# A change to a kernel

A Trainium2 kernel in Tile. Each change is traced through the code before it is run; then its result is given, and at the end why.

## The inputs

From the reference program:

~~~python
kernel_name = 'mk_sandwich_d1_jaxref_r4_72d827'
_drawn_inputs = setup_inputs
def setup_inputs(seed: int=0):
    np.random.seed(seed)
    _w = jnp.asarray
    def _L0_attn_setup():
        import jax, jax.numpy as jnp
        import numpy as np
        D_MODEL = 256
        NUM_HEADS = 16
        D_H = D_MODEL // NUM_HEADS
        BATCH, SEQ = (4, 512)
        key = jax.random.key(seed)
        kx, kq, kk, kv, ko = jax.random.split(key, 5)
        sigma = (2.0 / (D_MODEL + D_MODEL)) ** 0.5
        def trunc(k):
            return jax.random.truncated_normal(k, -3.0, 3.0, (D_MODEL, D_MODEL), dtype=jnp.float32) * sigma
        return {'x': jax.random.normal(kx, (BATCH, SEQ, D_MODEL), dtype=jnp.float32), 'Wq': trunc(kq), 'Wk': trunc(kk), 'Wv': trunc(kv), 'Wo': trunc(ko)}
    _L0_attn_in = _L0_attn_setup()
    def _L0_ffn_setup():
        import jax, jax.numpy as jnp
        import numpy as np
        ALPHA = 1.702
        LIMIT = 7.0
        TOP_K = 2
        key = jax.random.key(seed)
        ks = jax.random.split(key, 4)
        B, S, H, E, I = (2, 256, 256, 8, 512)
        return {'hidden_states': jax.random.normal(ks[0], (B, S, H), jnp.float32), 'router_weight': jax.random.normal(ks[1], (E, H), jnp.float32), 'router_bias': jnp.zeros((E,), jnp.float32), 'gate_up_proj': jax.random.normal(ks[2], (E, H, 2 * I), jnp.float32) * 0.02, 'gate_up_bias': jnp.zeros((E, 2 * I), jnp.float32), 'down_proj': jax.random.normal(ks[3], (E, I, H), jnp.float32) * 0.02, 'down_bias': jnp.zeros((E, H), jnp.float32)}
    _L0_ffn_in = _L0_ffn_setup()
    _d = {'L0_attn_x': _L0_attn_in['x'], 'L0_attn_Wq': _L0_attn_in['Wq'], 'L0_attn_Wk': _L0_attn_in['Wk'], 'L0_attn_Wv': _L0_attn_in['Wv'], 'L0_attn_Wo': _L0_attn_in['Wo'], 'L0_ffn_router_weight': _L0_ffn_in['router_weight'], 'L0_ffn_router_bias': _L0_ffn_in['router_bias'], 'L0_ffn_gate_up_proj': _L0_ffn_in['gate_up_proj'], 'L0_ffn_gate_up_bias': _L0_ffn_in['gate_up_bias'], 'L0_ffn_down_proj': _L0_ffn_in['down_proj'], 'L0_ffn_down_bias': _L0_ffn_in['down_bias']}
    _x0 = _d['L0_attn_x']
    _d['L0_attn_x'] = jax.random.normal(jax.random.fold_in(jax.random.key(seed), 1), (8, 1024, 256), dtype=_x0.dtype)
    del _x0
    return _d
def setup_inputs(seed=0):
    import zlib
    import numpy as np
    out = dict(_drawn_inputs(seed))
    spreads = {'L0_ffn_router_bias': (0.0, 0.486),
     'L0_ffn_gate_up_bias': (0.0, 0.1),
     'L0_ffn_down_bias': (0.0, 0.1)}
    factors = {}
    for name, (base, spread) in spreads.items():
        noise = np.random.default_rng([zlib.crc32(name.encode()), seed]).standard_normal(out[name].shape)
        drawn = base * np.exp(spread * noise) if base else spread * noise
        out[name] = jnp.asarray(drawn.astype(out[name].dtype))
    for name, factor in factors.items():
        out[name] = (out[name] * factor).astype(out[name].dtype)
    return out
~~~

## The kernel

This version passes the check below. Parts that the changes do not touch are left out, as marked.

~~~python
import itertools
from collections import deque
from contextlib import ExitStack
import concourse.bass as bass
import concourse.tile as tile
from concourse import mybir
from concourse.bass import ds, ts
from concourse.masks import make_identity
from concourse._compat import with_exitstack
F32 = mybir.dt.float32
AF = mybir.ActivationFunctionType
ALU = mybir.AluOpType
AX = mybir.AxisListType
PSUM = bass.MemoryType.PSUM
P = 128
# ... lines 16 to 19 left out
def piece(pe=0.0, dve=0.0, act=0.0, pool=0.0, after=0):
    return (pe, dve, act, pool), after
class Job:
    def __init__(self, gen, now):
        self.gen = gen
        self._next(now)
    def _next(self, now):
        got = next(self.gen, None)
        self.done = got is None
# ... lines 29 to 34 left out
    live = list(gens)
# ... lines 36 to 55 left out
):
    nc = tc.nc
    B, S, D = x.shape
    H = 16
    DH = D // H
    HS = 32
    HG = P // HS
    NG = H // HG
    VS = DH + 1
    KT = D // P
    NB = S // P
    QC = 512
    NC = S // QC
# ... lines 69 to 71 left out
    TB = 512
    NT = B * S // TB
    NTB = TB // P
    I32 = mybir.dt.int32
    TOPK = 2
    TS = 256
    TN = TS // P
    R = B * S + TS
# ... lines 80 to 82 left out
    NTILES = FULL + HALVES
# ... lines 84 to 91 left out
    small = ctx.enter_context(tc.tile_pool(name="small", bufs=4))
# ... lines 93 to 120 left out
    before = const.tile([P, P], F32, name="before")
# ... lines 122 to 144 left out
    wT = {
# ... lines 146 to 150 left out
    slots = const.tile([P, NT, TOPK, NTB], I32, name="slots")
# ... lines 152 to 154 left out
    routed = []
# ... lines 156 to 177 left out
    def load_x(b):
        xt = x_buffer(f"x_{b}")[:, : NB * D].rearrange("p (n d) -> p n d", n=NB)
        for t in range(NB // NTB):
            nc.sync.dma_start(out=xt[:, ts(t, NTB), :], in_=x_t[b * (NB // NTB) + t])
        return xt
    xs = {0: load_x(0)}
# ... lines 184 to 203 left out
    def loaded(ap, most, engine=mybir.EngineType.SP):
# ... lines 205 to 208 left out
    def slot_rows(at, n=TN):
        return xs_dram[ds(at, n * P), :].rearrange("(n p) d -> p n d", p=P)
    def blocks(i):
        return TN if i < FULL else 1
    def fill_tails():
# ... lines 214 to 217 left out
        for e in range(E):
            at = loaded(itail[0:1, e : e + 1], E * R)
            apart(nc.sync.dma_start(out=slot_rows(at), in_=zeros), "xs")
    LATE = 4
# ... lines 222 to 231 left out
    def table(nr):
        yield piece(dve=0.8)
# ... lines 234 to 237 left out
        most = taken
# ... lines 239 to 242 left out
        else:
            spare = tp.tile([P, KT, QC], F32, tag="aT0", name=f"spare_{nr}")
            most = spare[:, 1, 5 * NTILES - E : 5 * NTILES]
# ... lines 246 to 259 left out
        yield piece(dve=0.6)
        nf = tp.tile([P, NT + 1, E], F32, tag="nf", name=f"nf_{nr}")
        nc.vector.tensor_copy(nf, ni)
        yield piece(dve=0.7)
        if not first_ones:
            over = spare[:, 0, : NT * E].rearrange("p (r e) -> p r e", e=E)
# ... lines 266 to 284 left out
        yield piece(pe=0.6, dve=0.2, after=3 if first_ones else 5)
        ps = bank([P, 3], F32, name=f"segps_{nr}")
# ... lines 287 to 295 left out
        yield piece(pe=0.3, dve=0.9, after=2)
        ps = bank([P, 3], F32, name=f"firstps_{nr}")
# ... lines 298 to 314 left out
        at = tp.tile([P, 1], F32, tag="at", name=f"at_{nr}")
# ... lines 316 to 320 left out
        yield piece(dve=1.0)
# ... lines 322 to 328 left out
        if not first_ones:
            yield piece(dve=0.9)
            nc.vector.tensor_tensor(alone[:, 1:2], at, ends[:, 1:2], ALU.add)
            left = spare[:, 1, :NTILES]
# ... lines 333 to 340 left out
        yield piece(pe=0.5, dve=0.6, after=2 if first_ones else 5)
        ps = bank([P, 2, NTILES], F32, name=f"tabps_{nr}")
# ... lines 343 to 353 left out
            some = tp.tile([P, 1], F32, tag="some", name=f"some_{nr}")
# ... lines 355 to 431 left out
        yield piece(dve=0.2)
# ... lines 433 to 436 left out
        yield piece(pool=1.1, after=1)
# ... lines 438 to 453 left out
    tp = ctx.enter_context(tc.tile_pool(name="tables", bufs=1))
    ap2 = ctx.enter_context(tc.tile_pool(name="attn2", bufs=2))
    ps_b = ctx.enter_context(tc.tile_pool(name="ps_b", bufs=3, space=PSUM))
# ... lines 457 to 461 left out
    with ExitStack() as attn:
        ap0 = attn.enter_context(tc.tile_pool(name="attn0", bufs=1))
        ap1 = attn.enter_context(tc.tile_pool(name="attn1", bufs=1))
# ... lines 465 to 467 left out
        fourth.append(attn.enter_context(tc.tile_pool(name="ps_c", bufs=1, space=PSUM)))
        NU = 3
        vps, qPs, kPs = [], [], []
        uns, xnTs = {}, {}
        for i in range(2):
            vps.append(ap1.tile([P, NB, H * VS + HS - VS], F32, name=f"vpad{i}"))
        for i in range(NU):
            qPs.append(ap1.tile([P, S], F32, name=f"qP{i}"))
            kPs.append(ap1.tile([P, S], F32, name=f"kP{i}"))
        mxs = [ap1.tile([P, HG, NB, 3], F32, name=f"mx{i}") for i in range(2)]
        nm = ap1.tile([P, HS], F32, name="nm")
        def fill(i):
            in_order(nc.gpsimd.memset(qPs[i], 0.0))
            in_order(nc.gpsimd.memset(kPs[i], 1.0))
# ... lines 482 to 494 left out
        def begin():
# ... lines 496 to 513 left out
            xnTs[0] = ap0.tile([P, KT, S], F32, tag="xnT", name="xnT_0")
# ... lines 515 to 521 left out
            def apply(t, mv, rstd):
# ... lines 523 to 531 left out
                for n in range(NTB):
                    of = xt[:, t * NTB + n, :]
# ... lines 534 to 546 left out
            got = all_of(steps[0])
# ... lines 548 to 552 left out
            got = all_of(steps[1])
# ... lines 554 to 573 left out
        def others(wr):
# ... lines 575 to 587 left out
            ps = bank([P, KT, E], F32, name="rps")
            for kt in range(KT):
                nc.tensor.transpose(ps[:, kt, :], rwr[:, ts(kt, P)], ident[:E, :E])
# ... lines 591 to 598 left out
                out=bias_dram[:, :, : 2 * FT].rearrange("e p c -> p e c"), in_=bias
            )
            for e in range(E):
# ... lines 602 to 629 stand in the diff
                    vps[b % 2][:, ts(n2, 2), : H * VS].rearrange(
                        "p n (h c) -> p n h c", c=VS
                    )[:, :, :, :DH],
                    ps.rearrange("p n (h d) -> p n h d", d=DH),
                )
        def project_chunk(b, g2, name, c):
            ps = bank([P, QC], F32, name=f"pj{name}_{b}_{g2}_{c}")
            for kt in range(KT):
                nc.tensor.matmul(
                    ps, lhsT=wT[name][:, kt, ts(g2, P)], rhs=xnTs[b][:, kt, ts(c, QC)],
                    start=(kt == 0), stop=(kt == KT - 1),
                )
            nc.scalar.copy(uns[b, g2, name][:, ts(c, QC)], ps)
        def project(b, g2):
            for name in ("q", "k"):
                uns[b, g2, name] = ap0.tile(
# ... lines 646 to 652 stand in the diff
            row = qPs[u % NU].rearrange("(h r) (a n s) -> h r a n s", r=HS, n=TN, s=D)
            for a in range(S // (TN * D) if u >= NU else 0):
                nc.sync.dma_start(out=row[:, DH, a], in_=zeros[:HG, :, :D])
            for name, dsts in (("q", qPs), ("k", kPs)):
                for hh in range(HG):
                    nc.sync.dma_start(
                        out=dsts[u % NU][ds(hh * HS, DH), cols],
                        in_=uns[b, g // 2, name][ds((g % 2 * HG + hh) * DH, DH), cols],
                    )
        n = QC // P
# ... lines 663 to 688 stand in the diff
            mx = mxs[u % 2]
            edges = {}
            def rows():
                yield piece(dve=0.3)
                nc.vector.tensor_reduce(
                    nm.rearrange("p (h i) -> p h i", i=NB), mx, AX.X, ALU.max, negate=True,
# ... lines 695 to 697 left out
                for s in range(P // HS):
                    nc.vector.transpose(nmT[:, ts(s, HS)], nm[ts(s, HS), :])
                yield piece()
                for hh in range(HG):
# ... lines 702 to 707 left out
            left = [K + NB // 2]
            def counted_off():
                left[0] -= 1
                if not left[0]:
                    rows_of[u] = start(urgent, rows())
            def pair_of_heads(k, pair):
                kind, tiles = MAXIMA[k]
                ps = ps_a.tile([P, 2, QC], F32, tag="a", name=f"sa_{u}_{k}_{pair}")
                blocks = ps.rearrange("p h (b k) -> p h b k", k=P)
                heads = ts(pair, 2)
                def score(hh, part):
                    i, c, w = tiles[part]
                    at = sum(t[2] for t in tiles[:part])
                    r = ds((2 * pair + hh) * HS, HS)
                    nc.tensor.matmul(
                        ps[:, hh, ds(at, w)], lhsT=qP[r, ts(i, P)], rhs=kP[r, ds(c * QC, w)],
# ... lines 724 to 730 stand in the diff
                    i, c, w = tiles[0]
                    if kind == EDGE:
                        nc.vector.tensor_reduce(
                            mx[:, heads, i, 0:1], ps[:, :, : 3 * P], AX.X, ALU.max
                        )
                    elif kind == WHOLE:
                        nc.vector.tensor_reduce(mx[:, heads, i, 2:3], ps, AX.X, ALU.max)
                    elif w == P:
                        nc.vector.tensor_reduce(
                            mx[:, heads, tiles[1][0], 0:1], ps[:, :, P : 3 * P], AX.X, ALU.max
                        )
                    else:
                        nc.vector.tensor_reduce(
                            mx[:, heads, i : tiles[1][0] + 1 : n, 0], blocks[:, :, 0:4:2, :],
                            AX.X, ALU.max,
                        )
# ... lines 747 to 758 stand in the diff
                    edges[i] = ap2.tile([P, HG, 2, P], F32, tag="edge", name=f"edge_{u}_{i}")
                return edges[i]
            def masked_edges(i):
                d = edges.pop(i)
                yield piece(pool=1.25)
                in_order(nc.gpsimd.affine_select(
                    out=d, in_=d, compare_op=ALU.is_ge, fill=NEG,
# ... lines 766 to 776 stand in the diff
        def values_tiles(u):
            b, g = divmod(u, NG)
            qP, kP, vp = qPs[u % NU], kPs[u % NU], vps[b % 2]
            state = {}
            def pair_of_heads(k, pair, own):
                if k not in state:
                    state[k] = ptp.tile([P, HG, QC], F32, tag="pT", name=f"pT_{u}_{k}")
                pT = state[k]
                if own:
                    both = ps_a.tile([P, 2, QC], F32, tag="a", name=f"sb_{u}_{k}_{pair}")
                    banks = [both[:, hh, :] for hh in range(2)]
                else:
                    banks = [
                        bank([P, QC], F32, name=f"sb_{u}_{k}_{2 * pair + hh}") for hh in range(2)
                    ]
                def score(hh, at, j, q0, w):
                    r = ds((2 * pair + hh) * HS, HS)
                    nc.tensor.matmul(
                        banks[hh][:, ds(at, w)], lhsT=kP[r, ts(j, P)], rhs=qP[r, ds(q0, w)],
                        start=True, stop=True,
# ... lines 797 to 805 stand in the diff
                        nc.scalar.activation(pT[:, ts(pair, 2), :], both, AF.Exp)
                        return
                    for hh in range(2):
                        nc.scalar.activation(pT[:, 2 * pair + hh, :], banks[hh], AF.Exp)
                return scores, exps
            def masked(k):
                at = 0
                for _, j, q0, w in CELLS[k]:
                    if q0 == j * P:
                        d = state[k][:, :, ds(at, P)]
                        in_order(nc.gpsimd.affine_select(
                            out=d, in_=d, compare_op=ALU.is_ge, fill=0.0,
# ... lines 818 to 820 left out
            def weighted(part):
                base, width = PARTS[part]
                cells = []
                for k in range(K):
                    at = 0
# ... lines 826 to 831 left out
                for nth, (k, at, j, q0, w) in enumerate(cells):
                    for hh in range(HG):
                        nc.tensor.matmul(
                            av[ds(hh * HS, HS), ds(q0, w)],
                            lhsT=vp[:, j, ds((g * HG + hh) * VS, HS)],
                            rhs=state[k][:, hh, ds(at, w)],
# ... lines 838 to 840 left out
                for k in list(state):
                    if k < last or last == K - 1:
                        del state[k]
                def turned():
                    if not part:
                        while divided and not divided[-1][0]:
                            emit(urgent, divided[-1][1])
# ... lines 848 to 854 stand in the diff
                        mark[1] = start(urgent, normalize(u, chunks, avs_of[0], mark))
                return turned, (width, sum(w for *_, w in cells))
            return pair_of_heads, masked, weighted
        avs_of, divided, added = [None], [], set()
        aTs, finishes, turned_x = {}, [], set()
        def normalize(u, chunks, avs, mark):
            b, g = divmod(u, NG)
            for c in chunks:
                if (b, c) not in aTs:
                    pool, tag = (ap2, "aT") if b % 2 else (tp, f"aT{c}")
                    aTs[b, c] = pool.tile([P, KT, QC], F32, tag=tag, name=f"aT_{b}_{c}")
            yield piece(dve=0.25)
            nb = QC // HS
            ph = avs.rearrange("p (c s r) -> p c s r", c=NC, r=HS)[
                :, chunks[0] : chunks[-1] + 1
            ]
            rec = ap2.tile([P, NC, nb], F32, tag="rec", name=f"rec_{u}_{chunks[0]}", bufs=1)
# ... lines 872 to 874 left out
            pk = ap2.tile([P, QC], F32, tag="pk", name=f"pk_{u}_{chunks[0]}", bufs=1)
            rec, ph = rec.unsqueeze(3), ph[:, :, :, :DH]
            if len(chunks) < NC:
                ph = ph.to_broadcast([P, NC, nb, DH])
            put = nc.gpsimd.tensor_tensor(
                pk.rearrange("p (s c d) -> p c s d", c=NC, d=DH), ph,
                rec.to_broadcast([P, NC, nb, DH]), ALU.mult,
# ... lines 882 to 888 stand in the diff
            for c in chunks:
                for hh in range(HG):
                    nc.sync.dma_start(
                        out=aTs[b, c][ds((g % 2 * HG + hh) * DH, DH), g // 2, :],
                        in_=avn[ds(hh * HS + c * DH, DH), :],
                    )
            if g == NG - 1:
                for c in chunks:
                    finishes.append(start(back, finish(b, c)))
        def finish(b, c):
            last = b == B - 1
            aT = aTs.pop((b, c))
            nth = b * NC + c
            while nth > 1 and nth - 2 not in turned_x:
                yield piece(after=1)
            copy = nc.vector.tensor_copy if last and c == 0 else nc.scalar.copy
# ... lines 905 to 936 left out
        def normed(dst, src):
            mv, rstd = yield from ln_steps(src, NTB)
            yield piece(dve=0.2, after=2)
# ... lines 940 to 944 left out
            for n in range(NTB):
                yield piece(act=0.55, after=0 if n else 1)
                nc.scalar.activation(
                    dst[:, n, :D], src[:, n, :], AF.Identity,
# ... lines 949 to 954 stand in the diff
                yield from normed(xn, x1)
            else:
                mv, rstd = yield from ln_steps(x1, NTB)
                for n in range(NTB):
                    yield piece(pool=1.25)
# ... lines 960 to 965 stand in the diff
                ps = bank([P, NTB, P], F32, name=f"x2ps_{t}_{kt}")
                for n in range(NTB):
                    nc.tensor.transpose(ps[:, n, :], xn[:, n, ts(kt, P)], ident)
                nc.scalar.copy(xT[:, kt, :], ps.rearrange("p n c -> p (n c)"))
            yield piece(pe=0.6, act=0.3, after=1 + 2 * more)
            ps = bank([P, P], F32, name=f"lpsT_{t}")
            for kt in range(KT):
                for n in range(NTB):
                    nc.tensor.matmul(
# ... lines 975 to 980 stand in the diff
            lps = bank([P, NTB, HS], F32, name=f"lps_{t}")
            nc.tensor.transpose(lps.rearrange("p n r -> p (n r)"), lgT, ident)
            lg = ap2.tile([P, NTB, E], F32, tag="lg", name=f"lg_{t}")
            nc.vector.tensor_tensor(lg, lps[:, :, :E], rbias, ALU.add)
            yield piece(dve=0.4)
            mx = small.tile([P, NTB], F32, tag="lmx", name="lmx")
            nc.vector.tensor_reduce(mx, lg, AX.X, ALU.max)
            nc.vector.tensor_tensor(
                lg, lg, mx.unsqueeze(2).to_broadcast([P, NTB, E]), ALU.subtract
            )
            yield piece(act=0.25, after=1)
# ... lines 992 to 995 left out
            yield piece(dve=0.6, after=1)
            sm = small.tile([P, NTB], F32, tag="lsm", name="lsm")
            nc.vector.tensor_reduce(sm, sc, AX.X, ALU.add)
            nc.vector.reciprocal(sm, sm)
            nc.vector.tensor_tensor(
                sc, sc, sm.unsqueeze(2).to_broadcast([P, NTB, E]), ALU.mult
            )
# ... lines 1003 to 1008 stand in the diff
            nc.vector.tensor_tensor(gt, s_j, s_e, ALU.is_gt)
            nc.vector.tensor_tensor(ge, s_j, s_e, ALU.is_ge)
            for nth, (dst, with_it, op) in enumerate((
                (gt, upper, ALU.mult), (ge, lower, ALU.mult), (ge, gt, ALU.add),
# ... lines 1013 to 1020 stand in the diff
            for r in range(TOPK):
                nc.vector.tensor_scalar(is_r[:, r], rank, float(r), None, ALU.is_equal)
            nc.vector.tensor_scalar(chosen, rank, float(TOPK), None, ALU.is_lt)
            yield piece(pe=0.6, dve=0.2, after=1 + 4 * more)
# ... lines 1025 to 1033 left out
            slot = ap2.tile([P, NTB, E], F32, tag="slot", name=f"slot_{t}")
# ... lines 1035 to 1038 left out
            for n in range(NTB):
                nc.vector.tensor_tensor(slot[:, n, :], slot[:, n, :], so_far, ALU.add)
                after = counts[:, nth + 1, :]
                if n + 1 < NTB:
                    after = small.tile([P, E], F32, tag="after", name="after")
# ... lines 1044 to 1079 left out
        urgent, due, back = [], [], []
        rows_of = {}
        now = 0
        credit = [0.0] * 4
        def start(kind, gen):
            job = Job(gen, now)
            kind.append(job)
            return job
        def emit(kind, job):
# ... lines 1089 to 1134 stand in the diff
                    emit(kind, job)
        early = {}
        def load_early():
            flat = x_buffer("early")
            for i in range(IN_X):
                early[i] = flat[:, ts(i, XS)].rearrange("p (n d) -> p n d", n=TN)
                at = loaded(tables[NT - LATE][:, 1, i : i + 1], E * R)
                ahead_of(nc.sync.dma_start(out=early[i], in_=slot_rows(at)), "xs")
        engines = mybir.EngineType
        with tc.manual_schedule(
# ... lines 1145 to 1151 stand in the diff
                emit(due, more)
            jobs["v"] = start(due, values(0))
            UNITS = B * NG
            first, second = None, None
            behind, evacs = deque(), deque()
            def weights_due(s):
                while behind and behind[0][0] <= s:
                    _, of, part = behind.popleft()
# ... lines 1160 to 1167 stand in the diff
            for s in range(UNITS * K + LAG):
                u, k = divmod(s, K)
                u2, k2 = divmod(s - LAG, K)
                if k == 0:
                    first = maxima_tiles(u) if u < UNITS else None
                if k2 == 0:
# ... lines 1174 to 1202 stand in the diff
                a = [first[0](k, pair) for pair in range(2)] if first else []
# ... lines 1204 to 1235 stand in the diff
                else:
# ... lines 1237 to 1242 stand in the diff
            weights_due(UNITS * K + LAG)
            evacuate()
            fourth.clear()
            free[0] = True
    def pool(name, bufs, **where):
        return ctx.enter_context(
            tc.tile_pool(name=name, bufs=bufs, reuse_waits="tile", **where)
# ... lines 1250 to 1265 left out
    def load_tile(i):
        tab = tables[NT - LATE if i < EARLY else NT]
        xs_sb = early.pop(i, None)
        if xs_sb is None:
            at = loaded(tab[:, 1, i : i + 1], E * R)
            xs_sb = m4.tile([P, TN, XD], F32, tag="xs", name=f"xs_{i}")
# ... lines 1272 to 1288 left out
    def turned(i, xs_sb):
        ps = ps_x.tile([P, KT, TS], F32, tag="x", name=f"xtps_{i}")
        nb = blocks(i)
        for kt in range(KT):
            for n in range(nb):
                nc.tensor.transpose(ps[:, kt, ts(n, P)], xs_sb[:, n, ts(kt, P)], ident)
        xT = m2.tile([P, KT, TS], F32, tag="xsT", name=f"xsT_{i}")[:, :, : nb * P]
# ... lines 1296 to 1307 left out
    def quarter(i, f, xT, wg, bs, act):
        w = blocks(i) * P
        ps = ps_gu.tile([P, 2, TS], F32, tag="gu", name=f"gu_{i}_{f}")
# ... lines 1311 to 1320 left out
        gt = m3.tile([P, TS], F32, tag="gate", name=f"gate_{i}_{f}")[:, :w]
        nc.vector.tensor_scalar(gt, ps[:, 0, :w], bs[:, f : f + 1], LIMIT, ALU.add, ALU.min)
        sg = m3.tile([P, TS], F32, tag="sig", name=f"sig_{i}_{f}")[:, :w]
        nc.scalar.activation(sg, gt, AF.Sigmoid, scale=ALPHA)
# ... lines 1325 to 1371 left out
    def both(r, final=False, own=None):
        t = routed[r]
        def like(pool, tag, name, bufs=2):
# ... lines 1375 to 1389 left out
        of = results(t * TB * TOPK)
# ... lines 1391 to 1452 left out
    def tile_alone(i):
        xs_sb, wg, bs, wd = load_tile(i)
        xT = turned(i, xs_sb)
        act = m2.tile([P, FT, TS], F32, tag="act", name=f"act_{i}")
        last = None
        for f in range(FT):
            now = quarter(i, f, xT, wg, bs, act)
# ... lines 1460 to 1467 left out
    with tc.manual_schedule(engines={engines.PE, engines.DVE, engines.Activation}):
# ... lines 1469 to 1472 left out
        for i in range(IN_X, 2 * IN_X):
            at = loaded(tables[NT - LATE][:, 1, i : i + 1], E * R)
            early[i] = m4.tile([P, TN, XD], F32, tag="xs", name=f"xs_{i}")
            ahead_of(nc.sync.dma_start(out=early[i], in_=slot_rows(at)), "xs")
        xTs = {0: turned(0, loads[0][0])}
        behind, left = None, None
        waiting = deque()
        ready = 0
# ... lines 1481 to 1493 left out
        full = -1
        for nth, i in enumerate(order):
# ... lines 1496 to 1501 left out
            xT = xTs.pop(i)
            act = m2.tile([P, FT, TS], F32, tag="act", name=f"act_{i}")
            for f in range(FT):
# ... lines 1505 to 1507 left out
                left = now_left
# ... lines 1509 to 1533 left out
            ):
                waiting.append(ready)
                ready += 1
            if waiting and len(ends) < 2:
                work = both(waiting.popleft())
                next(work)
                wait = 2 if full < FULL - 3 else 1.5 if full < FULL - 1 else 1.625
                ends.append((full + wait, work))
            behind = lower_half(i, act, wd, bs, i == order[-1])
# ... lines 1543 to 1545 left out
        while ends and ends[0][1] in stepped:
            an_end(NTILES)
        later = {*again, *waiting}
# ... lines 1549 to 1561 left out
        for r in [*waiting, *range(ready, NT)]:
# ... lines 1563 to 1571 left out
_OUTS = [((8, 1024, 256), "float32")]
def kernel(**inputs):
# ... lines 1574 to 1580 left out
    for name in _INS:
        a = _np.ascontiguousarray(inputs[name])
        arrays[f"in_{name}_dram"] = a
        args.append(
            nc.dram_tensor(
# ... lines 1586 to 1588 left out
    for i, (shape, dtype) in enumerate(_OUTS):
        dt = _mybir.dt.from_np(_np.dtype(dtype))
        args.append(nc.dram_tensor(f"out_{i}_dram", shape, dt, kind="ExternalOutput").ap())
# ... lines 1592 to 1594 left out
    got = tuple(r.results[0][f"out_{i}_dram"] for i in range(len(_OUTS)))
    return got[0]
~~~

## The check

Each version is built for the chip and then run in the instruction-level simulator with its race detector on. The run must end, and the outputs must be finite and agree with the reference within bounds. A version can fail by a data race, a semaphore race, a deadlock, NaN or inf, wrong values, a read of memory that it has not written, or a refusal by the build. The simulator fills memory that was never written with NaN and refuses most reads of bytes that still belong to an earlier tile. Tile gives a tile its slot at its first write; tiles of one tag take their slots in the order in which the code first writes them, while other ready work may be reordered; a deadlock over slots is found when the kernel is built. The race detector takes semaphore waits and drains, with what follows from them, as order. Queue order serves between TensorE's matmuls and transposes, except in the row-tile case below; on another engine it does not order a compute instruction's write after an earlier compute instruction's read, whatever the distance. It also counts as data races, when nothing orders them, two engines on one PSUM bank and 32-partition quadrant, reads included; two matmuls from different row tiles of one tiling mode into one bank and quadrant; and two Pool instructions in which different Q7 cores both read or both write the same 16 partitions, the cores being counted from each operand's start partition. A wait on an engine's compute instruction covers its earlier compute instructions. Most reads of SBUF or PSUM bytes last written under another tensor's name are refused, padding included.

## Change 1, to the kernel above

~~~diff
--- before.py
+++ after.py
@@ -602,28 +602,35 @@
                 nc.sync.dma_start(
                     out=bias_dram[e, :, 2 * FT :], in_=down_b[e].partition_broadcast(P)
                 )
-        def prep(b):
+        def prep(b, until):
+            while b not in xs:
+                yield piece(after=1)
             xt = xs[b]
-            xnT = ap0.tile([P, KT, S], F32, tag="xnT", name=f"xnT_{b}")
-            xnTs[b] = xnT
             for t in range(NB // NTB):
                 mv, rstd = yield from ln_steps(xt[:, ts(t, NTB), :], NTB)
                 xn = ap3.tile([P, NTB, D], F32, tag="xn", name=f"xn_{b}_{t}")
                 for n in range(NTB):
                     yield piece(pool=1.25)
                     ln_apply(xn[:, n, :], xt[:, t * NTB + n, :], mv, rstd, n, nc.gpsimd)
+                while not until.done:
+                    yield piece(after=1)
+                if not t:
+                    xnTs[b] = xnT = ap0.tile([P, KT, S], F32, tag="xnT", name=f"xnT_{b}")
                 for kt in range(KT):
                     yield piece(pe=0.5, act=0.6, after=0 if kt else 2)
                     turn_x(b, t, xn, kt)
+                turned_xn[b] += 1
+        turned_xn = {0: NC}
         def values(b):
-            xnT = xnTs[b]
             for n2 in range(NB // 2):
+                while turned_xn[b] <= n2 * 2 // NTB:
+                    yield piece(after=1)
                 yield piece(pe=1.75, act=0.6, after=0 if n2 else 1)
                 ps = bank([P, 2, D], F32, name=f"vps_{b}_{n2}")
                 for k in range(2):
                     for kt in range(KT):
                         nc.tensor.matmul(
-                            ps[:, k, :], lhsT=xnT[:, kt, ts(2 * n2 + k, P)], rhs=wT["v"][:, kt, :],
+                            ps[:, k, :], lhsT=xnTs[b][:, kt, ts(2 * n2 + k, P)], rhs=wT["v"][:, kt, :],
                             start=(kt == 0), stop=(kt == KT - 1),
                         )
                 nc.scalar.copy(
@@ -646,7 +653,9 @@
                     [P, S], F32, tag=f"un{name}", name=f"un{name}_{b}_{g2}"
                 )
                 for c in range(NC):
-                    yield piece(pe=1.75, act=0.6, after=0 if c else 1)
+                    while turned_xn[b] <= c:
+                        yield piece(after=1)
+                    yield piece(pe=1.75, act=0.6)
                     project_chunk(b, g2, name, c)
         def spread(u, cols=slice(0, S)):
             b, g = divmod(u, NG)
@@ -663,26 +672,26 @@
         assert n == 4 and NC == 2
         WHOLE, EDGE, TWO = range(3)
         MAXIMA = [
-            (EDGE, [(3, 0, QC)]), (TWO, [(1, 0, 2 * P), (5, 1, 2 * P)]), (EDGE, [(7, 1, QC)]),
-            (WHOLE, [(4, 0, QC)]), (TWO, [(0, 0, P), (2, 0, 3 * P)]), (WHOLE, [(5, 0, QC)]),
+            (TWO, [(1, 0, 2 * P), (5, 1, 2 * P)]), (EDGE, [(3, 0, QC)]), (EDGE, [(7, 1, QC)]),
+            (WHOLE, [(4, 0, QC)]), (WHOLE, [(5, 0, QC)]), (TWO, [(0, 0, P), (2, 0, 3 * P)]),
             (TWO, [(4, 1, P), (6, 1, 3 * P)]), (WHOLE, [(6, 0, QC)]), (WHOLE, [(7, 0, QC)]),
         ]
         K = len(MAXIMA)
         LAG = K + 2
-        PARTS = [(0, QC), (QC, 2 * P), (QC + 2 * P, 2 * P)]
+        PARTS = [(0, QC), (QC, 2 * P), (QC + 2 * P, P), (QC + 3 * P, P)]
         CELLS = [
             [(0, 1, P, 3 * P), (0, 3, 3 * P, P)],
             [(0, 2, 2 * P, 2 * P), (0, 0, 0, 2 * P)],
             [(0, 0, 2 * P, 2 * P), (1, 4, 4 * P, 2 * P)],
             [(1, 5, 5 * P, P), (1, 0, 4 * P, 2 * P), (1, 1, 4 * P, P)],
             [(1, 1, 5 * P, P), (1, 2, 4 * P, 2 * P), (1, 3, 4 * P, P)],
-            [(1, 3, 5 * P, P), (2, 7, 7 * P, P), (2, 6, 6 * P, 2 * P)],
-            [(2, 0, 6 * P, 2 * P), (2, 1, 6 * P, 2 * P)],
-            [(2, 2, 6 * P, 2 * P), (2, 3, 6 * P, 2 * P)],
-            [(2, 4, 6 * P, 2 * P), (2, 5, 6 * P, 2 * P)],
+            [(1, 3, 5 * P, P), *((2, j, 6 * P, P) for j in (6, 0, 1))],
+            [(2, j, 6 * P, P) for j in (2, 3, 4, 5)],
+            [(3, j, 7 * P, P) for j in (7, 0, 1, 2)],
+            [(3, j, 7 * P, P) for j in (3, 4, 5, 6)],
         ]
         assert len(CELLS) == K and all(sum(w for *_, w in cells) == QC for cells in CELLS)
-        ends_at = {max(k for k in range(K) if p in {c[0] for c in CELLS[k]}): p for p in range(3)}
+        ends_at = {max(k for k in range(K) if p in {c[0] for c in CELLS[k]}): p for p in range(len(PARTS))}
         def maxima_tiles(u):
             b, g = divmod(u, NG)
             qP, kP = qPs[u % NU], kPs[u % NU]
@@ -724,7 +733,9 @@
                         start=True, stop=True,
                     )
                 scores = [
-                    [lambda hh=hh, part=part: score(hh, part) for hh in range(2)]
+                    (tiles[part][2], [
+                        lambda hh=hh, part=part: score(hh, part) for hh in range(2)
+                    ])
                     for part in range(len(tiles))
                 ]
                 def reduce():
@@ -747,12 +758,10 @@
                 def copies():
                     i, c, w = tiles[0]
                     if kind == EDGE:
-                        nc.scalar.copy(of_edge(i - 2)[:, heads, 1, :], blocks[:, :, 3, :])
-                    elif kind == TWO and w == P:
-                        nc.scalar.copy(of_edge(i)[:, heads], blocks[:, :, 0:4:3, :])
+                        nc.scalar.copy(of_edge(3)[:, heads, i // n, :], blocks[:, :, 3, :])
                     elif kind == TWO:
-                        for t, at in zip(tiles, (1, 3)):
-                            nc.scalar.copy(of_edge(t[0])[:, heads, 0, :], blocks[:, :, at, :])
+                        at = slice(0, 4, 3) if w == P else slice(1, 4, 2)
+                        nc.scalar.copy(of_edge(i)[:, heads], blocks[:, :, at, :])
                 return scores, reduce, copies
             def of_edge(i):
                 if i not in edges:
@@ -766,11 +775,12 @@
                     base=0, pattern=[[0, HG], [0, 2], [-1, P]], channel_multiplier=1,
                 ))
                 yield piece(dve=1.2, after=1)
-                nc.vector.tensor_reduce(mx[:, :, i : i + 3 : 2, 1], d, AX.X, ALU.max)
+                by = n if i % 2 else 2
+                nc.vector.tensor_reduce(mx[:, :, i : i + by + 1 : by, 1], d, AX.X, ALU.max)
                 counted_off()
             def done(k):
                 kind, tiles = MAXIMA[k]
-                for i in {1: [1], 2: [5], 4: [0], 6: [4]}.get(k, []):
+                for i in {0: [1], 2: [3], 5: [0], 6: [4]}.get(k, []):
                     start(urgent, masked_edges(i))
                 counted_off()
             return pair_of_heads, done
@@ -797,9 +807,9 @@
                     )
                 scores, at = [], 0
                 for _, j, q0, w in CELLS[k]:
-                    scores.append([
+                    scores.append((w, [
                         lambda hh=hh, a=(at, j, q0, w): score(hh, *a) for hh in range(2)
-                    ])
+                    ]))
                     at += w
                 def exps():
                     if own:
@@ -848,7 +858,7 @@
                         avs_of[0] = ap2.tile([P, S], F32, tag="avs", name=f"avs_{u}", bufs=1)
                     nc.vector.transpose(avs_of[0][:, ds(base, width)], av)
                     credit[1] -= 0.2 + width / 960
-                    if part == 2 or not part and g == NG - 1:
+                    if part == len(PARTS) - 1 or not part and g == NG - 1:
                         chunks = (0, 1) if g < NG - 1 else (min(part, 1),)
                         mark = [False, None]
                         divided.append(mark)
@@ -882,7 +892,7 @@
             )
             in_order(put)
             mark[0] = True
-            yield piece(dve=0.65, after=1)
+            yield piece(dve=0.65, after=3)
             avn = ap2.tile([P, QC], F32, tag="avn", name=f"avn_{u}_{chunks[0]}", bufs=1)
             nc.vector.transpose(avn, pk)
             yield piece(after=1)
@@ -949,6 +959,7 @@
                     bias=shift[:, n : n + 1], scale=rstd[:, n : n + 1],
                 )
             yield piece(after=1)
+        passed = {"xT": 0, "gt": 0}
         def route(t, x1, last):
             xn = ap2.tile([P, NTB, XD], F32, tag="xn2", name=f"xn2_{t}")
             if t >= NT - TN - 1:
@@ -960,6 +971,8 @@
                     ln_apply(xn[:, n, :D], x1[:, n, :], mv, rstd, n, nc.gpsimd)
             turned_x.add(t)
             more = 1 if last else 0
+            while passed["xT"] < t:
+                yield piece(after=1)
             xT = ap2.tile([P, KT, TB], F32, tag="xT", name=f"xT_{t}", bufs=1)
             for kt in range(KT):
                 yield piece(pe=0.5, act=0.6, after=0 if kt else 2)
@@ -975,6 +988,7 @@
                         ps[ds(n * HS, HS), :], lhsT=rw32[:, kt, :], rhs=xT[:, kt, ts(n, P)],
                         start=(kt == 0), stop=(kt == KT - 1),
                     )
+            passed["xT"] += 1
             lgT = ap2.tile([P, P], F32, tag="lgT", name=f"lgT_{t}")
             nc.scalar.copy(lgT, ps)
             yield piece(pe=0.2, dve=0.2, after=1 + more)
@@ -1003,6 +1017,8 @@
             rank = ap2.tile([P, NTB, E], F32, tag="rank", name=f"rank_{t}")
             s_j = sc.unsqueeze(2).to_broadcast([P, NTB, E, E])
             s_e = sc.unsqueeze(3).to_broadcast([P, NTB, E, E])
+            while passed["gt"] < t:
+                yield piece(after=1)
             gt = ap2.tile([P, NTB, E, E], F32, tag="gt", name=f"gt_{t}", bufs=1)
             ge = ap2.tile([P, NTB, E, E], F32, tag="ge", name=f"ge_{t}", bufs=1)
             yield piece(dve=0.85)
@@ -1013,8 +1029,9 @@
             )):
                 yield piece(pool=0.8, after=0 if nth else 1)
                 in_order(nc.gpsimd.tensor_tensor(dst, dst, with_it, op))
-            yield piece(dve=0.45, after=1)
+            yield piece(dve=0.45, after=3)
             nc.vector.tensor_reduce(rank, ge, AX.X, ALU.add)
+            passed["gt"] += 1
             yield piece(dve=0.5)
             is_r = ap2.tile([P, TOPK, NTB, E], F32, tag="is_r", name=f"is_r_{t}")
             chosen = ap2.tile([P, NTB, E], F32, tag="chosen", name=f"chosen_{t}")
@@ -1089,46 +1106,58 @@
             job.run(now)
             if job.done:
                 kind.remove(job)
-        def candidates():
-            for kind in (urgent, due[:1], back):
+        def candidates(large=False):
+            later = large and ("p1" not in jobs or jobs["p1"].done)
+            for kind in (urgent, back, due[:3]) if later else (urgent, due[:3], back):
                 for job in list(kind):
                     yield (due if kind is not urgent and kind is not back else kind), job
         def earn(*us):
             for i, more in enumerate(us):
                 credit[i] = min(credit[i] + more, 1.3 if i in (0, 3) else 0.9)
-        def affordable(least, most):
-            for kind, job in candidates():
-                if job.ready <= now and least <= job.cost[0] <= most and all(
-                    not cost or has >= 0 or (kind is urgent and not i)
+        def affordable(least, most, short, over):
+            for kind, job in candidates(least >= 1.0):
+                if job.ready <= now and least <= job.cost[0] <= most and job.cost[1] <= short and all(
+                    not cost or has >= 0 or (kind is urgent and not i) or (over and not i % 2)
                     for i, (cost, has) in enumerate(zip(job.cost, credit))
                 ):
                     return kind, job
-        def spend(least=0.0, most=9.0):
-            found = affordable(least, most)
+        def spend(least=0.0, most=9.0, short=9.0, over=False):
+            found = affordable(least, most, short, over)
             if found:
                 kind, job = found
                 found = job.cost
+                import sys as _s
+                if job.cost[0]: _s.stderr.write(f"   PE {job.cost[0]} {'urg' if kind is urgent else 'due' if kind is due else 'back'} {job.gen.__qualname__.split('.')[-1]}\n")
                 for i, cost in enumerate(job.cost):
                     credit[i] -= cost
                 emit(kind, job)
             return found
-        def pump(*us, most=9.0, big=False):
+        def extras(most=0.0, short=9.0):
             nonlocal now
+            while spend(most=most, short=short):
+                pass
+            now += 1
+        def pump(*us):
             earn(*us)
-            if big:
-                spend(least=0.1, most=0.6)
-                spend(least=1.0)
-                most = 0.29
-            while True:
-                got = spend(most=most)
-                if not got:
-                    break
-                if got[0] >= 0.3 and most <= 1.0:
-                    most = min(most, 0.29)
-            now += 1
-        def finish_by(*jobs):
-            while not all(job.done for job in jobs):
-                emit(due, due[0])
+            extras(most=9.0)
+        large, jobs, xs_wanted = [0.0], {}, [1]
+        def load_next_x():
+            b = xs_wanted[0]
+            if b < B and b not in xs and (b < 3 or (b - 3) * NC + 1 in added):
+                xs[b] = load_x(b)
+        def finish_by(*names):
+            for name in names:
+                while not jobs[name].done:
+                    import sys as _s
+                    _s.stderr.write(f"FORCED {name}\n")
+                    first = jobs.get("x") if name in ("p0", "v") else None
+                    if not first or first.done:
+                        emit(due, jobs[name])
+                    elif xs_wanted[0] in xs:
+                        emit(due, first)
+                    else:
+                        emit(back, back[0])
+                        load_next_x()
         def finish_all():
             while urgent or due or back:
                 for kind, job in candidates():
@@ -1145,7 +1174,6 @@
             engines={engines.PE, engines.DVE, engines.Activation, engines.SP}
         ):
             free[0] = False
-            jobs = {}
             wr = begin()
             more = start(due, others(wr))
             for _ in range(2 * KT):
@@ -1160,8 +1188,6 @@
                     turned, (_, columns) = of[2](part)
                     evacs.append(turned)
                     credit[0] -= 0.1 + columns / 600
-            def free_x(b):
-                return b < 2 or (b - 2) * NC + 1 in added
             def evacuate():
                 while evacs:
                     evacs.popleft()()
@@ -1174,29 +1200,29 @@
                     second = values_tiles(u2) if u2 >= 0 else None
                 if first:
                     b, g = divmod(u, NG)
-                    if k == 2 and g == 1:
-                        finish_by(jobs["v"], jobs["p1"])
-                    if k == 2 and g < NG - 1:
+                    if k == 4 and g == 1:
+                        finish_by("v", "p1")
+                    if k == (4 if g == 1 else 2) and g < NG - 1:
                         spread(u + 1)
-                    if k == 2 and g == 1 and b + 1 < B:
-                        while not free_x(b):
-                            emit(back, back[0])
-                        if b + 1 not in xs:
-                            xs[b + 1] = load_x(b + 1)
-                        jobs["x"] = start(due, prep(b + 1))
+                    if k == 0 and g == 1 and b + 1 < B:
+                        turned_xn[b + 1] = 0
+                        jobs["x"] = start(due, prep(b + 1, jobs["p1"]))
+                    if k == 4 and g == 1 and b + 1 < B:
+                        jobs["v"] = start(due, values(b + 1))
                     if k == 4 and g == 0:
                         jobs["p1"] = start(due, project(b, 1))
                     if k == 4 and g == 2 and b + 1 < B:
                         jobs["p0"] = start(due, project(b + 1, 0))
-                    if b + 1 < B and b + 1 not in xs and (g or k > 4) and free_x(b):
-                        xs[b + 1] = load_x(b + 1)
-                    if k == K - 4 and g == NG - 1 and b + 1 < B:
-                        jobs["v"] = start(due, values(b + 1))
+                        due.insert(0, due.pop())
+                    xs_wanted[0] = b + 1
+                    if g or k > 4:
+                        load_next_x()
                     if k == K - 2 and g == NG - 1 and b + 1 < B:
-                        finish_by(jobs["p0"])
+                        finish_by("p0")
                         spread(u + 1)
                 if second and k2 == 0:
                     while not rows_of[u2].done:
+                        _s.stderr.write(f"FORCED rows\n")
                         emit(urgent, rows_of[u2])
                 if u == UNITS - 1 and not early and NT - LATE in known:
                     load_early()
@@ -1204,32 +1230,53 @@
                 v = [second[0](k2, pair, not first) for pair in (1, 0)] if second else []
                 low = [*(a[0][0] if a else []), *(v[1][0] if v else [])]
                 high = [*(v[0][0] if v else []), *(a[1][0] if a else [])]
-                for strips in itertools.zip_longest(high, low, fillvalue=[]):
-                    for heads in strips:
-                        for score in heads:
-                            score()
-                us = 2.05
+                strips, at = [deque(high), deque(low)], [0, 0]
+                while any(strips):
+                    of = min((of for of in range(2) if strips[of]), key=lambda of: at[of])
+                    columns, heads = strips[of].popleft()
+                    at[of] += columns
+                    for score in heads:
+                        score()
+                us, rate = 2.0, 0.8
+                import sys as _s
+                _s.stderr.write(f"STEP {s} u {u} k {k} routed {len(routed)} turned {len(turned_x)} due {len(due)} back {len(back)} urg {len(urgent)} credit {[round(c,1) for c in credit]} large {round(large[0],2)} due0 {due[0].gen.__qualname__.split(chr(46))[-1] if due else None}\n")
                 kind = MAXIMA[k][0] if first else WHOLE
                 of_dve = {WHOLE: 1.22, EDGE: 0.98, TWO: 0.72}[kind]
                 of_act = 1.2 + {WHOLE: 0.0, EDGE: 0.36, TWO: 0.65}[kind]
                 evacuate()
+                if a and v:
+                    earn(0.0, us - of_dve, us - of_act, us - 0.35)
+                    extras(short=0.7)
                 for pair in range(2):
                     if v:
                         v[pair][1]()
                     if a:
                         a[pair][1]()
                         a[pair][2]()
-                    if not pair and a and v:
-                        pump(0.0, us - of_dve, us - of_act, us - 0.35, most=0.0)
                 if second:
                     second[1](k2)
                     if k2 in ends_at:
                         behind.append((s + 1, second, ends_at[k2]))
                 if first:
                     first[1](k)
+                weighing = bool(behind) and behind[0][0] <= s
                 weights_due(s)
                 if a and v:
-                    pump(2 * us - 2.07, us - of_dve, us - of_act, us - 0.35, most=0.6, big=True)
+                    earn(0.0, us - of_dve, us - of_act, us - 0.35)
+                    large[0] = min(large[0] + (0.0 if weighing else rate), 1.5)
+                    if not weighing and large[0] >= 0.5 and spend(1.0, over=True):
+                        large[0] -= 1
+                        weighing = True
+                    left = full = 0.6 if weighing else 0.9
+                    while True:
+                        got = spend(0.1, left, over=True)
+                        if not got:
+                            break
+                        left -= got[0]
+                    if not weighing and left > full - 0.4 and large[0] > -1 and spend(1.0, over=True):
+                        large[0] -= 1
+                    extras()
+                    credit[0] = 0.0
                 elif a:
                     pump(1.6, 1.2, 1.2, 1.6)
                     pump(0.0, 1.2, 1.2, 1.6)
@@ -1237,6 +1284,7 @@
                     pump(1.2, 2.0, 0.8, 1.4)
                 if s == UNITS * K + 3 and not early:
                     while NT - LATE not in known:
+                        _s.stderr.write(f"FLUSH {s}\n")
                         emit(back, back[0])
                     load_early()
             evacuate()
~~~

### Trace

1. Hunks in order.
- `prep`: gains `until`, waits for `xs[b]`, creates `xnT` (ap0, bufs=1) only after `until.done`, and counts `turned_xn`.
- `values`, `project`: wait on `turned_xn[b]` and read `xnTs[b]` late.
- `MAXIMA` reordered. `PARTS` goes from 3 to 4. `CELLS` 5 to 8 are recut.
- Scores carry widths.
- `copies`, `masked_edges`, `done`: new pairing of `edge` tiles (ap2, bufs=2) and `mx` indices.
- `turned`: last part is `len(PARTS) - 1`. `after` values change.
- `route`: `passed` counters serialise `xT`, `gt`, `ge` (bufs=1).
- Scheduler: `due[:3]`, `extras`, `load_next_x`, a new `finish_by`, and stderr prints.
- Main loop: job start points move, `free_x` is removed, strips are interleaved by column, and `extras` runs before the pair loop.

2. Is the edge pairing right?
- k=0, TWO, tiles 1 and 5, w=2P. Blocks are [q1k0, q1k1, q5k4, q5k5]. `slice(1,4,2)` takes the diagonals 1 and 3 into edge 1. `done(0)` masks edge 1 with `by = 4`, so `1:6:4` writes rows 1 and 5.
- k=1, EDGE i=3: block 3 goes to `of_edge(3)[..., 0]`.
- k=2, EDGE i=7: block 3 goes to index `7 // 4 = 1`. `done(2)` masks edge 3, and `3:8:4` writes rows 3 and 7.
- k=5, tiles 0 and 2, w=P: `slice(0,4,3)` takes q0k0 and q2k2. `by = 2` gives `0:3:2`.
- k=6 gives rows 4 and 6 the same way.
- All eight diagonals are written, and both halves of each edge tile are filled before masking. `left = 9 + 4 = 13` matches nine `done` calls plus four `masked_edges`.
- Slots: edge 1 is written at k=0, edge 3 at k=1, edge 0 at k=5. Edge 0 needs edge 1's reduce on DVE. That is an urgent job started four steps earlier, with `extras` run twice per step. The pairing holds.

3. Do the cells cover the causal triangle once?
- Part 1 is unchanged. For q4 the keys are 4, 0, 1, 2, 3. For q5 they are 4, 5, 0, 1, 2, 3.
- Part 2 (q6): keys 6, 0, 1 at k=5 and 2, 3, 4, 5 at k=6.
- Part 3 (q7): keys 7, 0, 1, 2 and 3, 4, 5, 6.
- Each row of `CELLS` sums to 4P, so the assert passes. `ends_at` is {2:0, 5:1, 6:2, 8:3}, with distinct keys.
- `pT` lifetime: part 1 holds states 2 to 5, part 2 holds 5 to 6, part 3 holds 7 to 8. The longest span is still four tiles. `del state[k]` for `k < last` keeps state 5 for part 2.
- In parts 2 and 3 every cell has the full width P, so the first matmul covers the whole region. The `start` flags are left out.
- `min(part, 1)` for part 3 is 1. Coverage is complete.

4. Is `xnT` (one slot) overwritten while still read?
- `jobs["p1"]` is started at g=0, k=4. `prep(b+1, jobs["p1"])` starts at g=1, k=0 and waits `while not until.done`, so all p1 reads of `xnT_b` are emitted first.
- `values(b)` also reads `xnT_b`, and `prep` does not wait for it. It is forced only at g=1, k=4.
- For b≥1, `values(b)` started at the previous batch's g=1, k=4. It has had about 32 steps and sits near the head of `due`.
- For b=0 it starts before the loop and has nine steps before `prep(1)` exists. It precedes p1 in `due`. Both cost pe=1.75, so `affordable` picks `values` whenever it is ready, and only its first piece has `after=1`.
- Its four pieces therefore come before p1's four. This candidate for a slot deadlock closes on list order.

5. Is `vps[b % 2]` overwritten too early? This buffer is fixed, so emission order defines the data.
- `values(b+1)` starts at s = (4b+1)·9+4 = 36b+13 and writes the buffer last used by batch b−1.
- The last reader is unit u2 = 4b−1, with k2=8 at s = (4b−1)·9+8+11 = 36b+10. Its part 3 is queued for s+1 = 36b+11 and emitted by `weights_due` in that step.
- Two steps separate the last read from the earliest write, and Tile orders the write after it.
- First read for b+1 is at u2 = 4b+4, part 0: s = 36b+36+11+3 = 36b+50. `finish_by("v")` runs at s = 36(b+1)+13 = 36b+49, one step earlier. The old force at k=2 was two steps before that. The margin is one step and is enough.

6. Is `spread(u+1)` at g=1, k=4 in time? It writes `qPs[(u+1)%3]`, last read by the scores of unit u−2 at s = 9(u−2)+19 = 9u+1. Step 9u+4 comes after that. The maxima of u+1 start at 9u+9.

7. `uns` tags have one slot each.
- p1 writes `unq_b_1` after `spread` of g=1 (emitted at g=0, k=2), which is the last reader of `uns[b,0]`.
- p0 of b+1 starts at g=2, k=4, after `spread` of g=3 at g=2, k=2.
- `due.insert(0, due.pop())` moves p0 to the front. It spins on `turned_xn[b+1] <= c` until `prep` has turned the chunk. Chunk c is 512 tokens, which equals step t of `prep`.
- For `values`, n2=0,1 need count 1 and n2=2,3 need count 2.
- `turned_xn[b+1] = 0` is set before either job starts. No read precedes its writer.

8. Does `finish_by` terminate?
- For "v" at g=1, k=4, `jobs["x"]` is already `prep(b+1)`. If v were unfinished, `prep` would be driven while it spins on p1, which is not emitted in that branch. Step 4 makes it likely that v is done by then, and the loop body is then skipped.
- For "p1", `first` is None and the job is emitted directly.
- For "p0", `prep` is driven first and p1 is already done. A finished job leaves `due`, and `first.done` then diverts.

9. x buffers.
- The old condition was `free_x(b)`: `b < 2 or (b-2)*NC+1 in added`, for loading b+1.
- The new one uses b' = b+1: `b' < 3 or (b'-3)*NC+1 in added`. This is the same condition.
- The forced flush at g=1, k=2 is replaced by `prep`'s wait and by the `else` branch of `finish_by`.

10. Is `_s` bound before use? The first use in the loop is `FORCED rows` under `second and k2 == 0`. `second` stays None until s=11, and `import sys as _s` runs in step 0. `jobs` is now bound before the schedule block, and `candidates` tests membership before it indexes.

11. `passed` counters.
- Route t waits for t earlier routes. This matches nth = b·NC+c if t is nth; the call site is left out.
- The `xT` count rises after its last matmul read, and the `gt` count rises after the reduce of `ge`. Both add order and remove none.
- `finish_all` cycles through every job, so spinning jobs do not starve others.

12. PSUM.
- The strips change only the issue order. Each head has its own bank (`ps[:, hh]` is 512 fp32, and `banks[hh]` is a separate tile or, with `own`, one half of `both`), and head to row tile is fixed per bank. No two row tiles share a bank.
- `extras(short=0.7)` runs with `most=0.0` before the exps while the `sb` banks are held. It admits only pieces with no PE cost, and every printed piece that calls `bank` has a PE cost.
- The fourth part adds one `av` per unit. `evacuate()` empties the previous one before the next `weights_due`. The allocation line is left out.

13. Weighing. No certain fault was found. What remains possible is a slot deadlock under the manual order, coming from up to three concurrent `due` jobs or from the extra `av` bank. The riskiest new access is the early write of `vps[(b+1)%2]`. It is closed by the start condition `k == 4 and g == 1`, which falls two steps after the last `weights_due` of batch b−1. The prints are host-side only. The forecast is a pass.

Verdict before the run: it passes the check (chance of passing: 66 in 100).

### Result

The version passed the check.

## Why change 1 passed

A near version deadlocked:

~~~text
DeadlockException: Deadlock detected!
Tile ge_5_9602 (needed by I-9649, InstTensorTensor from kernel.py::1020) is waiting for a slot of tag 'ge' of pool 'attn2' (bufs=1); all of that tag's slots are held by ge_4_9099.
Tile xps_5_0_1_9692 (needed by I-9693, InstMatmult from kernel.py::485) is waiting for a slot of tag 'b' of pool 'ps_b' (bufs=3); all of that tag's slots are held by av_16_0_9617, sb_16_4_0_9657, sb_16_4_1_9658.
If the tiles on a line above must be live at the same time, raise bufs= for their tag or give some of them another tag.
  line 1630, in kernel: with _tile.TileContext(nc) as tc:
~~~

From that version to this one (the hunks that bear on the fault; 7 others are left out):

~~~diff
--- before.py
+++ after.py
@@ -960,4 +960,5 @@
                 )
             yield piece(after=1)
+        passed = {"xT": 0, "gt": 0}
         def route(t, x1, last):
             xn = ap2.tile([P, NTB, XD], F32, tag="xn2", name=f"xn2_{t}")
@@ -1014,4 +1018,6 @@
             s_j = sc.unsqueeze(2).to_broadcast([P, NTB, E, E])
             s_e = sc.unsqueeze(3).to_broadcast([P, NTB, E, E])
+            while passed["gt"] < t:
+                yield piece(after=1)
             gt = ap2.tile([P, NTB, E, E], F32, tag="gt", name=f"gt_{t}", bufs=1)
             ge = ap2.tile([P, NTB, E, E], F32, tag="ge", name=f"ge_{t}", bufs=1)
@@ -1026,4 +1032,5 @@
             yield piece(dve=0.45, after=3)
             nc.vector.tensor_reduce(rank, ge, AX.X, ALU.add)
+            passed["gt"] += 1
             yield piece(dve=0.5)
             is_r = ap2.tile([P, TOPK, NTB, E], F32, tag="is_r", name=f"is_r_{t}")
~~~

The weak place is `ge`, which has one slot (`bufs=1`). `candidates` offers every job in `back`, and `finish` waits only for `nth - 2`, so neighbouring token tiles can interleave (the call of `route` is left out). DVE is named in `tc.manual_schedule`, so it keeps emission order. The change widens the gap before the last reader of `ge` to `piece(dve=0.45, after=3)`.

The rule comes from the code and the message: a one-slot tile is freed only after its last reader, so where both run on an engine that keeps emission order, the next write must be emitted behind that reader.

The near version lacked that guard. `ge_5_9602`, needed by I-9649, waits for the slot held by `ge_4_9099`. Counting on from `s_j` at line 1014 of the near version, line 1020 is `nc.vector.tensor_tensor(ge, s_j, s_e, ALU.is_ge)`. I-9649 is therefore that write for tile 5, emitted ahead of tile 4's `nc.vector.tensor_reduce(rank, ge, AX.X, ALU.add)` on the same engine. The wait of `xps_5_0_1_9692` is likely a consequence, since `av_16_0_9617` is emptied by a DVE transpose behind the blocked write.

Here `while passed["gt"] < t` holds tile t back, and `passed["gt"] += 1` follows the reduce, so the cycle cannot form. The starting kernel had no counter and was likely protected only by the shorter `after=1`. The counter as the only difference is not run. The near version's deadlock was found at the build, so it gave no program.

On a chip. No chip run of this version is shown, and a pass in the simulator leaves that open.

The trace in hindsight. The trace ranked the wrong risk first: step 13 names `vps` and `due` jobs, while the near version deadlocked on `ge`, likely between `back` jobs. Step 11 holds the deciding lines but never ties them to `after=3` or traces the cycle.

False steps:
- Step 2, "started four steps earlier": `done(0)` to k=5 is five steps.
- Step 11, "cycles through every job": `candidates` offers only `due[:3]` of `due`.

Steps 3, 11 and 12 rested on left-out lines (`start` flags, the `route` call, the `av` allocation). Step 4 assumed how readiness is set. The pass settles, at the build, the slot doubts over `av` and concurrent `due` jobs.

To carry over. When a change to a manually ordered schedule delays the last reader of a `bufs=1` tile in a job that can interleave with its successor, check that the successor's first write of that tag is emitted after that reader, above all when both run on one engine.
